# A change to a kernel

A Trainium2 kernel in raw Bass. Each change is traced through the code before it is run; then its result is given, and at the end why.

## The inputs

From the reference program:

~~~python
kernel_name = 'mk_xattn_ffn_d2_seqx_r8_d050d2'
~~~

The reference program's inputs, by name, type and shape:

~~~text
x: float32 [16, 128, 128]
ctx_1024: float32 [16, 128, 128]
fside_BxSx4_0: float32 [16, 128, 4]
L0_xattn_Wq: float32 [1024, 128]
L0_xattn_bq: float32 [1024]
L0_xattn_Wk: float32 [1024, 128]
L0_xattn_bk: float32 [1024]
L0_xattn_Wv: float32 [1024, 128]
L0_xattn_bv: float32 [1024]
L0_xattn_Wo: float32 [128, 1024]
L0_xattn_bo: float32 [128]
L0_xattn_Wg: float32 [16, 8]
L0_xattn_bg: float32 [16]
L0_ffn_w1: float32 [512, 128]
L0_ffn_b1: float32 [512]
L0_ffn_w2: float32 [128, 512]
L0_ffn_b2: float32 [128]
L1_xattn_igate_kernel: float32 [384, 8]
L1_xattn_igate_bias: float32 [8]
L1_xattn_fgate_kernel: float32 [384, 8]
L1_xattn_fgate_bias: float32 [8]
L1_ffn_router_w: float32 [128, 16]
L1_ffn_gate_w: float32 [16, 128, 64]
L1_ffn_up_w: float32 [16, 128, 64]
L1_ffn_down_w: float32 [16, 64, 128]
L1_ffn_shared_gate_w: float32 [128, 128]
L1_ffn_shared_up_w: float32 [128, 128]
L1_ffn_shared_down_w: float32 [128, 128]
~~~

## The kernel

This version passes the check below. Parts that the changes do not touch are left out, as marked.

~~~python
from contextlib import ExitStack
import math
import concourse.bass as bass
from concourse import mybir
F32 = mybir.dt.float32
BF16 = mybir.dt.bfloat16
F16 = mybir.dt.float16
ALU = mybir.AluOpType
ACT = mybir.ActivationFunctionType
AX = mybir.AxisListType
P = 128
B = 16
# ... lines 13 to 24 left out
H1 = 8
HW1 = P // H1
GH1 = H1 // 2
STACK = 3 * HW1
# ... lines 29 to 43 left out
def after(eng, sem, value):
    if isinstance(value, int) and value <= 0:
        return
    eng.wait_ge(sem, value)
class Order:
    def __init__(self, sem):
        self.eng, self.sem, self.n = None, sem, 0
    def on(self, eng):
        self.eng = eng
        return self
    def add(self, ins):
        self.n += 1
        ins.then_inc(self.sem, 1)
    def sync(self):
        self.eng.wait_ge(self.sem, self.n)
# ... lines 59 to 61 left out
def over_batches(eng, slots):
    for b in range(2):
        slots(b, b, 0)
    for half in range(2):
        with eng.Fori(0, 3) as i:
# ... lines 67 to 72 left out
def build(nc, T, out, stage):
    ctx = ExitStack()
    with ctx:
        def sb(name, shape, dt=F32, where=ctx):
            return where.enter_context(nc.sbuf_tensor(name, shape, dt))
        x_sb = sb("x_sb", [P, B, P])
        ctx_sb = sb("ctx_sb", [P, B, P])
        ctxT2 = sb("ctxT2", [P, 2, B, P], F16)
        ident = sb("ident", [P, P])
        identb = sb("identb", [P, P], BF16)
        bnst = sb("bnst", [P, B, 6])
        mv = sb("mv", [P, B, 2])
        rstd = sb("rstd", [P, B])
        steps = dict(dve=Order(ctx.enter_context(nc.semaphore("dve_order"))),
                     pool=Order(ctx.enter_context(nc.semaphore("pool_order"))),
                     asked=ctx.enter_context(nc.semaphore("sqrt_asked")),
                     shift=sb("ln_shift", [P, B]),
                     shift_ready=ctx.enter_context(nc.semaphore("ln_shift_ready")),
                     dve_xn=ctx.enter_context(nc.semaphore("dve_xn")),
# ... lines 92 to 94 left out
        later = dict(
# ... lines 96 to 105 left out
            moe_w2=sb("moe_w2", [P, 3, 2, NC, P], F16),
            rw2=sb("rw2", [P, 2, E1], F16),
            rowmax=sb("rowmax", [P, B, 1]),
            gk=sb("gk", [P, 3, 2, H1]),
            gb=sb("gb", [P, 2, H1]),
# ... lines 111 to 116 left out
            q_ready=ctx.enter_context(nc.semaphore("ffn_q_ready")),
        )
        for_attention = ExitStack()
        with for_attention:
            attention_phases(nc, T, sb, for_attention, x_sb, ctx_sb, ctxT2, ident, identb, bnst, mv, rstd,
                             later, steps)
        for name, shape, dt in (("order_i", [P, E1], mybir.dt.int32), ("desc", [P, E1], F32),
                                ("coefT", [P, B, P], BF16), ("spread", [P, EC, 2, FX], BF16)):
            later[name] = sb(name, shape, dt)
        with ExitStack() as for_mlstm:
            ahead = dict(
# ... lines 128 to 139 stand in the diff
                                ahead)
        if stage >= 4:
            with ExitStack() as scope:
                moe_phase(nc, sb, scope, x_sb, ident, identb, bnst, mv, rstd, steps, later, out)
        else:
            s_out = ctx.enter_context(nc.semaphore("s_out"))
            with nc.Block() as block:
                @block.sync
                def _(sp):
                    sp.dma_start(out.rearrange("b s d -> s b d"), x_sb[:]).then_inc(s_out, 16)
                    sp.wait_ge(s_out, 16)
def attention_phases(nc, T, sb, scope, x_sb, ctx_sb, ctxT2, ident, identb, bnst, mv, rstd, later, steps):
    buf = dict(
        xT2=sb("xT2", [P, 2, B, P], F16, scope),
        wT2=sb("wT2", [P, 3, 2, CH, P], F16, scope),
        woT=sb("woT", [P, CH, P], F32, scope),
        kron2=sb("kron2", [P, 2, H0, GN], F16, scope),
        spin=sb("spin", [P, B, P], F16, scope),
        spun=sb("spun", [P, 2, H0, P], F16, scope),
# ... lines 159 to 168 left out
        emb2=sb("emb2", [P, 2, 2, NG, P], F16, scope),
        vx2=sb("vx2", [P, 2, 2, H0, DK + 1], F16, scope),
    )
    with ExitStack() as prep:
        prepare_phase(nc, T, sb, prep, x_sb, ctx_sb, ctxT2, ident, identb, bnst, mv, rstd, steps, **buf)
    with ExitStack() as loop:
        attention_loop(nc, T, sb, loop, x_sb, ctxT2, identb, ident, bnst, mv, later, steps, **buf)
def prepare_phase(nc, T, sb, scope, x_sb, ctx_sb, ctxT2, ident, identb, bnst, mv, rstd, steps,
# ... lines 177 to 184 left out
    place = sb("place", [P, B, 4], F32, scope)
# ... lines 186 to 210 left out
    spin_hi = sb("spin_hi", [P, 2 * P], F16, scope)
    spin2 = sb("spin2", [P, 2 * P], F16, scope)
# ... lines 213 to 217 left out
    mix_hi = sb("mix_hi", [P, H0, TERMS], F16, scope)
    mix2 = sb("mix2", [P, H0, TERMS], F16, scope)
    mixer = sb("mixer", [P, H0, HALF, TERMS], F16, scope)
    spun_hi = sb("spun_hi", [P, 4, 4 * P], F16, scope)
# ... lines 222 to 227 left out
        sem(n) for n in ("x_in", "ctx_in", "wo_in", "box_in", "wgh_in", "bias_in"))
# ... lines 229 to 231 left out
        sem(n) for n in ("lnshift_ready", "xn_dve", "xn_act", "xn_pool"))
    boxes_ready, repeat_ready, kinds_ready, beta_psum, beta_ready, picked_psum, picked_read, sizes_ready = (
        sem(n) for n in ("boxes_ready", "repeat_ready", "kinds_ready", "beta_psum", "beta_ready", "picked_psum", "picked_read", "sizes_ready"))
    tr_psum, hi_ready, lo_ready, wo_ready = sem("tr_psum"), sem("hi_ready"), sem("lo_ready"), sem("wo_ready")
    dist_ready, square_ready, clip_ready, log_ready, frac_ready, wave_ready, emb_hi, bias_psum, biasT_ready, bo_psum = (
        sem(n) for n in ("dist_ready", "square_ready", "clip_ready", "log_ready", "frac_ready", "wave_ready",
                         "emb_hi", "bias_psum", "biasT_ready", "bo_psum"))
    phase_ready, sizes_psum, angle_ready, rounds_ready, spin_ready, spin_floor, spin_hi_ready, spin2_ready = (
        sem(n) for n in ("phase_ready", "sizes_psum", "angle_ready", "rounds_ready", "spin_ready", "spin_floor",
                         "spin_hi_ready", "spin2_ready"))
    wider_ready, wider_psum, mix_read, mix2_ready, mixer_ready, spun_psum, spun_hi_ready, spun_ready, wgp_ready = (
        sem(n) for n in ("wider_ready", "wider_psum", "mix_read", "mix2_ready", "mixer_ready", "spun_psum",
                         "spun_hi_ready", "spun_ready", "wgp_ready"))
    XN_ACT, XN_POOL = 1, 1
    XN_DVE = 4 - XN_ACT - XN_POOL
    def halves(n):
        if n < 4:
            return ctxT2[:, 0, 4 * n:4 * n + 4], ctxT2[:, 1, 4 * n:4 * n + 4], 1.0
# ... lines 250 to 261 left out
    def columns_of_places():
        return place[:, :, 0:2].unsqueeze(3).to_broadcast([P, B, 2, GN])
    def spun_bank(c):
        return psB[:, c % 4].rearrange("p (j h) m -> p j (h m)", j=2)
    with nc.Block() as block:
        @block.sync
        def _(sp):
            sp.dma_start(box[:], T["fside_BxSx4_0"].rearrange("b s c -> s b c")).then_inc(box_in, 16)
            sp.dma_start(x_sb[:], T["x"].rearrange("b s d -> s b d")).then_inc(x_in, 16)
            sp.dma_start(ctx_sb[:], T["ctx_1024"].rearrange("b s d -> s b d")).then_inc(ctx_in, 16)
            for k, name in enumerate(("L0_xattn_Wq", "L0_xattn_Wk", "L0_xattn_Wv")):
                sp.dma_start(raw[:, k], T[name].rearrange("(c p) d -> p c d", p=P)).then_inc(w_in[k], 16)
            sp.dma_start(raw[:, 3], T["L0_xattn_Wo"].rearrange("p (c d) -> p c d", d=P)).then_inc(wo_in, 16)
        @block.scalar
        def _(act):
            act.dma_start(wgh[:, 0:8], T["L0_xattn_Wg"]).then_inc(wgh_in, 16)
            with nc.allow_non_contiguous_dma(reason="16 words of bg, once"):
                act.dma_start(wgh[:, 8:9], T["L0_xattn_bg"].rearrange("(h o) -> h o", o=1)).then_inc(wgh_in, 16)
            nc.scalar.preload_act_table(ACT.Ln)
            act.wait_ge(boxes_ready, 1)
            nc.scalar.copy(half_of_kinds(0), columns_of_places()).then_inc(kinds_ready, 1)
            def beta_out(t):
                act.wait_ge(beta_psum, t + 1)
                nc.scalar.copy(beta[:, 4 * t:4 * t + 4], psB[:, t]).then_inc(beta_ready, 1)
# ... lines 286 to 296 left out
            def evacuate(n):
                act.wait_ge(tr_psum, n + 1)
                hi, _, up = halves(n)
# ... lines 300 to 304 left out
            def spun_high(c):
# ... lines 306 to 308 left out
                nc.scalar.copy(spun_hi[:, c % 4], psB[:, c % 4].rearrange("p a m -> p (a m)")
# ... lines 310 to 313 left out
            nc.scalar.activation(rstd[:], rstd[:], ACT.Sqrt).then_inc(steps["given"], 1)
# ... lines 315 to 324 left out
            for t in range(4):
                b = 4 * t + 3
                nc.scalar.activation(xn[:, b], x_sb[:, b], ACT.Identity, bias=lnshift[:, b:b + 1],
                                     scale=rstd[:, b:b + 1]).then_inc(xn_act, 1)
# ... lines 329 to 335 left out
            nc.scalar.copy(spin_hi[:], angle[:]).then_inc(spin_hi_ready, 1)
            nc.scalar.preload_act_table(ACT.Exp)
            act.wait_ge(wave_ready, 1)
            nc.scalar.copy(emb2[:, 0, 0], wave[:, 0]).then_inc(emb_hi, 1)
# ... lines 340 to 346 left out
        def _(pool):
# ... lines 348 to 374 left out
            for t in range(4):
                b = 4 * t + 2
                g.tensor_scalar(xn[:, b], x_sb[:, b], mv[:, b, 0:1], rstd[:, b:b + 1],
                                ALU.subtract, ALU.mult).then_inc(xn_pool, 1)
# ... lines 379 to 390 left out
        def _(dve):
# ... lines 392 to 463 left out
            v.tensor_scalar(rstd[:], mv[:, :, 1], LN_EPS, None, ALU.add).then_inc(steps["asked"], 1)
# ... lines 465 to 481 left out
            def low_half(n):
                dve.wait_ge(hi_ready, n + 1)
                hi, lo, up = halves(n)
                v.scalar_tensor_tensor(out=lo, in0=psT[:, n % 3], scalar=up, in1=hi, op0=ALU.mult,
                                       op1=ALU.subtract).then_inc(lo_ready, 1)
# ... lines 487 to 504 left out
            v.scalar_tensor_tensor(out=rounds[:], in0=rounds[:], scalar=ROUND, in1=turned[:], op0=ALU.subtract,
                                   op1=ALU.subtract).then_inc(rounds_ready, 1)
# ... lines 507 to 511 left out
            v.scalar_tensor_tensor(out=flat(whole[:].rearrange("p b g m -> p (b g) m")),
                                   in0=flat(whole[:].rearrange("p b g m -> p (b g) m")), scalar=ROUND,
                                   in1=flat(turns[:].rearrange("p b g m -> p (b g) m")), op0=ALU.subtract,
                                   op1=ALU.subtract).then_inc(frac_ready, 1)
            for t in range(4):
                for b in range(4 * t, 4 * t + XN_DVE):
                    v.tensor_scalar(xn[:, b], x_sb[:, b], mv[:, b, 0:1], rstd[:, b:b + 1],
                                    ALU.subtract, ALU.mult).then_inc(xn_dve, 1)
# ... lines 520 to 540 left out
        def _(pe):
# ... lines 542 to 565 left out
            nc.tensor.transpose(wgp_psum, wgk[:].rearrange("h k n -> h (k n)"),
                                ident[0:H0, 0:H0]).then_inc(wider_psum, 1)
# ... lines 568 to 589 left out
            nc.tensor.transpose(psA[:, 3, 0:3 * CH], biases[:], ident[0:3 * CH, 0:3 * CH]).then_inc(bias_psum, 1)
# ... lines 591 to 624 left out
def attention_loop(nc, T, sb, scope, x_sb, ctxT2, identb, ident, bnst, mv, later, steps,
# ... lines 626 to 645 left out
    qp_psum, q_ready, kp_psum, k_ready, vp_psum, vhi_ready, v_ready = (
        sem(n) for n in ("qp_psum", "q_ready", "kp_psum", "k_ready", "vp_psum", "vhi_ready", "v_ready"))
    max_psum, negmax_ready, score_psum, prob_ready, geo_psum, gprob_ready, gphi_ready, gplo_ready = (
        sem(n) for n in ("max_psum", "negmax_ready", "score_psum", "prob_ready", "geo_psum", "gprob_ready",
                         "gphi_ready", "gplo_ready"))
    pv_psum, rsum_ready, att_ready, attT_psum, attT_ready, op_psum, x1_ready, stat_ready = (
        sem(n) for n in ("pv_psum", "rsum_ready", "att_ready", "attT_psum", "attT_ready", "op_psum",
                         "x1_ready", "stat_ready"))
    dist_ready, square_ready, clip_ready, log_ready, turns_ready, whole_ready, frac_ready = (
        sem(n) for n in ("geo_dist_ready", "geo_square_ready", "geo_clip_ready", "geo_log_ready", "geo_turns_ready", "geo_whole_ready",
                         "geo_frac_ready"))
# ... lines 657 to 671 left out
    with nc.Block() as block:
        @block.sync
        def _(sp):
            ffn_in, moe_in, moe_w = later["ffn_in"], later["moe_in"], later["moe_w"]
            sp.dma_start(later["w1"][:], T["L0_ffn_w1"].rearrange("(c p) d -> p c d", p=P)).then_inc(ffn_in, 16)
            sp.dma_start(later["w2"][:], T["L0_ffn_w2"].rearrange("p (c d) -> p c d", d=P)).then_inc(ffn_in, 16)
            with nc.allow_non_contiguous_dma(reason="640 words of biases, once"):
                sp.dma_start(later["b1"][:], T["L0_ffn_b1"].rearrange("(c p) -> p c", p=P)).then_inc(ffn_in, 16)
                sp.dma_start(later["b2"][:], T["L0_ffn_b2"].rearrange("(p o) -> p o", o=1)).then_inc(ffn_in, 16)
            sp.dma_start(later["rw"][:], T["L1_ffn_router_w"]).then_inc(moe_in, 16)
            for k, name in enumerate(("gate", "up")):
                sp.dma_start(moe_w[:, k, 0:EC].rearrange("p c (two f) -> p (c two) f", two=2),
                             T[f"L1_ffn_{name}_w"].rearrange("e p f -> p e f")).then_inc(moe_in, 16)
                sp.dma_start(moe_w[:, k, EC], T[f"L1_ffn_shared_{name}_w"]).then_inc(moe_in, 16)
            sp.dma_start(moe_w[:, 2, 0:EC], T["L1_ffn_down_w"].rearrange("e f d -> (e f) d")
                         .rearrange("(c p) d -> p c d", p=P)).then_inc(moe_in, 16)
            sp.dma_start(moe_w[:, 2, EC], T["L1_ffn_shared_down_w"]).then_inc(moe_in, 16)
        @block.gpsimd
        def _(pool):
# ... lines 691 to 693 left out
            def low_emb(g, par):
                pool.wait_ge(emb_hi, g)
                gated()
                nc.gpsimd.tensor_tensor(emb2[:, par, 1], wave[:, par], emb2[:, par, 0],
                                        ALU.subtract).then_inc(emb_lo_odd if par else emb_lo_even, 2)
            def low_gprob(b, u):
                pool.wait_ge(gphi_ready, UN * b + u + 1)
                gated()
                nc.gpsimd.tensor_tensor(gprob2[:, u % 2, 1], gprob[:, u % 2], gprob2[:, u % 2, 0],
                                        ALU.subtract).then_inc(gplo_ready, 1)
# ... lines 704 to 865 left out
        def _(act):
# ... lines 867 to 872 left out
            def v_hi(b, par, half):
                act.wait_ge(vp_psum, 2 * b + half + 1)
                after(act, pv_psum, UN * (b - 1))
                nc.scalar.copy(vx2[:, par, 0, 8 * half:8 * half + 8, 0:DK],
                               aux[half][:].rearrange("p a m -> p (a m)").rearrange("p (h e) -> p h e", e=DK)
                               ).then_inc(vhi_ready, 1)
            def attT_out(b, half, frm):
                act.wait_ge(attT_psum, 2 * b + half + 1)
                after(act, op_psum, b)
                nc.scalar.copy(attT[:, 4 * half:4 * half + 4], aux[frm][:]).then_inc(attT_ready, 1)
            def gprob_hi(b, u):
                act.wait_ge(gprob_ready, UN * b + u + 1)
                after(act, pv_psum, UN * b + u - 1)
                nc.scalar.copy(gprob2[:, u % 2, 0], gprob[:, u % 2]).then_inc(gphi_ready, 1)
# ... lines 887 to 900 left out
            def high_emb(g, par):
                after(act, wave_ready, g - 1)
                after(act, geo_psum, UN * (g - 1))
                nc.scalar.copy(emb2[:, par, 0], wave[:, par]).then_inc(emb_hi, 1)
# ... lines 905 to 954 left out
        def _(dve):
# ... lines 956 to 980 left out
            def v_lo(b, par, half):
                dve.wait_ge(vhi_ready, 2 * b + half + 1)
                v.tensor_tensor(vx2[:, par, 1, 8 * half:8 * half + 8, 0:DK],
                                aux[half][:].rearrange("p a m -> p (a m)").rearrange("p (h e) -> p h e", e=DK),
                                vx2[:, par, 0, 8 * half:8 * half + 8, 0:DK], ALU.subtract).then_inc(v_ready, 1)
            def residual(b):
                dve.wait_ge(op_psum, b + 1)
                dve.wait_ge(x_biased, 4)
                v.tensor_tensor(x_sb[:, b], x_sb[:, b], aux[0][:, 0], ALU.add).then_inc(x1_ready, 1)
                dve.wait_ge(x1_ready, b + 1)
                v.bn_stats(bnst[:, b], x_sb[:, b]).then_inc(stat_ready, 1)
                v.tensor_reduce(later["rowmax"][:, b], x_sb[:, b], AX.X, ALU.max).then_inc(max_ready, 1)
            def distance(g, par):
                after(dve, turns_ready, g - 3)
                after(dve, whole_ready, g - 3)
                for n in range(NG):
                    ins = v.tensor_scalar(arg[:, par, n], beta[:, g], alpha[:, g, n:n + 1], gamma[:, g, n:n + 1],
                                          ALU.subtract, ALU.mult)
# ... lines 999 to 1008 left out
            def fraction(g, par):
                dve.wait_ge(whole_ready, g - 1)
                dve.wait_ge(turns_ready, g - 1)
                v.scalar_tensor_tensor(out=flat(whole[:, par]), in0=flat(whole[:, par]), scalar=ROUND,
                                       in1=flat(turns[:, par]), op0=ALU.subtract,
                                       op1=ALU.subtract).then_inc(frac_ready, 1)
# ... lines 1015 to 1066 left out
            aggregate(v, steps["dve"].on(dve), mv, bnst, range(B - 1))
            residual(B - 1)
def quantise_weights(nc, dve, order, later, stage):
# ... lines 1070 to 1082 left out
    if stage == 2:
        order.sync()
        for w in (w1, w2):
            order.add(v.tensor_scalar(w[:], w[:], ROUND, -128.0, ALU.subtract, ALU.max))
# ... lines 1087 to 1097 left out
def aggregate(v, order, mv, bnst, rows):
    for b in rows:
        order.add(v.bn_aggr(mv[:, b], bnst[:, b]))
def layernorm_all(v, steps, count, order, dve, first, bnst, mv, rstd, eps=LN_EPS):
    aggregate(v, order, mv, bnst, range(first, B))
    order.sync()
    v.tensor_scalar(rstd[:], mv[:, :, 1], eps, None, ALU.add).then_inc(steps["asked"], 1)
    dve.wait_ge(steps["given"], count)
    order.then(v.reciprocal(rstd[:], rstd[:]))
    v.scalar_tensor_tensor(out=steps["shift"][:], in0=mv[:, :, 0], scalar=-1.0, in1=rstd[:], op0=ALU.mult,
                           op1=ALU.mult).then_inc(steps["shift_ready"], 1)
ACT_XN = 1
def dve_normalises(v, steps, t, xn, x_sb, mv, rstd):
    for b in range(4 * t, 4 * t + 4 - ACT_XN):
        v.tensor_scalar(xn[:, b], x_sb[:, b], mv[:, b, 0:1], rstd[:, b:b + 1],
                        ALU.subtract, ALU.mult).then_inc(steps["dve_xn"], 1)
def act_normalises(nc, act, steps, phase, xn, x_sb, rstd):
    act.wait_ge(steps["shift_ready"], phase)
    for b in range(B):
        if b % 4 >= 4 - ACT_XN:
            nc.scalar.activation(xn[:, b], x_sb[:, b], ACT.Identity, bias=steps["shift"][:, b:b + 1],
                                 scale=rstd[:, b:b + 1]).then_inc(steps["act_xn"], 1)
def wait_normalised(pe, steps, phase, t):
# ... lines 1121 to 1133 stand in the diff
    def sem(name):
        return scope.enter_context(nc.semaphore(name))
    q1, q2, b1, b2, ws, q_ready = (later[k] for k in ("q1", "q2", "b1", "b2", "ws", "q_ready"))
    q1T = sb("q1T", [P, FC, P], BF16, scope)
    q2T = sb("q2T", [P, FC, P], BF16, scope)
    sc1 = sb("sc1", [P, FC], F32, scope)
# ... lines 1140 to 1159 left out
        sem(n) for n in ("ffn_top_ready", "ffn_top_psum", "ffn_inv_ready", "ffn_qT_psum", "ffn_qT_ready",
                         "ffn_back_psum"))
    xT_psum, xf_ready, xq_ready, h_psum, hid_ready, sc1_ready = (
        sem(n) for n in ("ffn_xT_psum", "ffn_xf_ready", "ffn_xq_ready", "ffn_h_psum", "ffn_hid_ready",
                         "ffn_sc1_ready"))
    hr_ready, hq_ready, y_psum, sc2_ready, y_done = (
        sem(n) for n in ("ffn_hr_ready", "ffn_hq_ready", "ffn_y_psum", "ffn_sc2_ready", "ffn_y_done"))
    with nc.Block() as block:
        @block.sync
        def _(sp):
            gk, gb, w_in = later["gk"], later["gb"], later["gate_in"]
            for k, name in enumerate(("L1_xattn_igate", "L1_xattn_fgate")):
                with nc.allow_non_contiguous_dma(reason="small gate weights, once"):
                    sp.dma_start(gk[:, :, k], T[name + "_kernel"].rearrange("(s p) h -> p s h", p=P)).then_inc(w_in, 16)
                sp.dma_start(gb[:, k], T[name + "_bias"].rearrange("(o h) -> o h", o=1)
                             .to_broadcast([P, H1])).then_inc(w_in, 16)
            for place, part in enumerate((0, 0, 1)):
                stack_part(sp, ahead["kS"], ctxT2, place, part, ahead["kS_in"])
        @block.gpsimd
        def _(pool):
            order = steps["pool"].on(pool)
            pool.wait_ge(xq_ready, NT)
            nc.gpsimd.memset(ahead["rowW"][:], -1.0).then_inc(ahead["rows_set"], 1)
            nc.gpsimd.memset(ahead["rowX"][:], 1.0).then_inc(ahead["rows_set"], 1)
        @block.scalar
        def _(act):
            act.wait_ge(steps["asked"], 2)
            nc.scalar.activation(rstd[:], rstd[:], ACT.Sqrt).then_inc(steps["given"], 1)
            act.wait_ge(qT_psum, 1)
            nc.scalar.copy(q1T[:], psW[:, :, 0:P]).then_inc(qT_ready, 1)
            act_normalises(nc, act, steps, 1, xn, x_sb, rstd)
            act.wait_ge(qT_psum, 2)
            nc.scalar.copy(q2T[:], psW[:, :, 0:P]).then_inc(qT_ready, 1)
# ... lines 1193 to 1212 left out
            for t in range(NT):
                act.wait_ge(y_psum, t + 1)
                if t >= 2:
                    act.wait_ge(back_psum, t - 1)
                nc.scalar.activation(xf[:, t % 2], psY[t % 2][:], ACT.Identity, bias=sc2[:, 1:2],
                                     scale=sc2[:, 0:1]).then_inc(y_ready, 1)
# ... lines 1219 to 1224 stand in the diff
            order = steps["dve"].on(dve)
            def scales(k):
                dve.wait_ge(top_psum, k + 1)
                order.then(v.tensor_reduce(topall[:, k:k + 1], psR[:], AX.X, ALU.max))
                order.then(v.tensor_scalar(step[:, k:k + 1], topall[:, k:k + 1], Q_EPS, 1.0 / 255.0,
                                           ALU.max, ALU.mult))
# ... lines 1231 to 1233 left out
            layernorm_all(v, steps, 2, order, dve, B - 1, bnst, mv, rstd)
            rowmax = later["rowmax"][:].rearrange("p b o -> p (b o)")
            order.then(v.tensor_tensor(rowmax, rowmax, mv[:, :, 0], ALU.subtract))
            order.then(v.tensor_tensor(rowmax, rowmax, rstd[:], ALU.mult))
            v.tensor_reduce(top[:, 0:1], rowmax, AX.X, ALU.max).then_inc(top_ready, 1)
            for t in range(NT):
                dve_normalises(v, steps, t, xn, x_sb, mv, rstd)
                if t == 0:
                    scales(0)
            def quant_bias(bias, sc, rc):
# ... lines 1244 to 1246 left out
                order.then(v.tensor_scalar(bias, bias, ROUND, None, ALU.subtract))
                order.then(v.tensor_tensor(bias, bias, sc, ALU.mult))
            for t in range(NT):
                dve.wait_ge(xf_ready, t + 1)
                order.then(v.tensor_scalar(xf[:, t % 2], xf[:, t % 2], 255.0, ROUND, ALU.min, ALU.add))
                v.tensor_scalar(xq[:, TG * t:TG * t + TG].rearrange("p b d -> p (b d)"), xf[:, t % 2], ROUND,
                                None, ALU.subtract).then_inc(xq_ready, 1)
# ... lines 1254 to 1266 left out
            def whole(t):
                order.sync()
                dve.wait_ge(hr_ready, sum(BY_ACT[:t + 1]))
                v.tensor_scalar(hq[:, t], hid[:, t], ROUND, 255.0, ALU.subtract, ALU.min).then_inc(hq_ready, 1)
            def residual(t):
                dve.wait_ge(back_psum, t + 1)
                xs = x_sb[:, TG * t:TG * t + TG]
                v.tensor_tensor(xs, xs, psT[t % 2][:], ALU.add).then_inc(y_done, 1)
            def statistics(t):
                dve.wait_ge(y_done, t + 1)
                for b in range(TG * t, TG * t + TG):
                    order.add(v.bn_stats(bnst[:, b], x_sb[:, b]))
# ... lines 1279 to 1292 left out
            aggregate(v, order, mv, bnst, range(B - TG))
            statistics(NT - 1)
        @block.tensor
        def _(pe):
            mm_ = nc.tensor.matmul
            def widest(k):
                pe.wait_ge(top_ready, k + 1)
                mm_(psR[:], top[:, k:k + 1].to_broadcast([P, P]), ident[:], start=True,
                    stop=True).then_inc(top_psum, 1)
            for k, q in enumerate((q1, q2)):
# ... lines 1303 to 1305 left out
                for c in range(FC):
                    mm = nc.tensor.transpose(psW[:, c, 0:P], q[:, c], identb[:])
# ... lines 1308 to 1310 left out
            for t in range(NT):
# ... lines 1312 to 1314 left out
                for j in range(TG):
                    mm = nc.tensor.transpose(psT[t % 2][:, j], xn[:, TG * t + j], ident[:])
# ... lines 1317 to 1334 left out
            def turn_back(t):
# ... lines 1336 to 1338 left out
                for j in range(TG):
                    mm = nc.tensor.transpose(psT[t % 2][:, j], xf[:, t % 2, j * P:(j + 1) * P], ident[:])
# ... lines 1341 to 1346 left out
def mlstm_phase(nc, T, sb, scope, x_sb, ctx_sb, ctxT2, ident, identb, bnst, mv, rstd, steps, later, ahead):
    G = 2
    GH = H1 // G
    VW = HW1 + 1
# ... lines 1351 to 1356 left out
    qT2 = sb("qT2", [P, 2, B, P], F16, scope)
    gk, gb = later["gk"], later["gb"]
    gk2 = sb("gk2", [P, 2, 3, 2 * H1], F16, scope)
    gates = sb("gates", [P, 2, 2, 2, GH1, HALF], F32, scope)
    gb_turned = sb("gb_turned", [P, 2, H1], F32, scope)
# ... lines 1362 to 1366 left out
    gain = sb("gain", [P, P], F32, scope)
    peak = sb("peak", [P, P], F32, scope)
    guard = sb("guard", [P, P], F32, scope)
    peak3 = sb("peak3", [P, NSPLIT, P], BF16, scope)
    gain3 = sb("gain3", [P, NSPLIT, P], BF16, scope)
    gain_left = sb("gain_left", [P, P], F32, scope)
# ... lines 1373 to 1380 stand in the diff
    num = sb("num", [P, B, H1, VW], F32, scope)
    square = sb("square", [P, 2, H1, HW1], F32, scope)
    msq = sb("msq", [P, B, H1], F32, scope)
    factor = sb("factor", [P, B, H1], F32, scope)
    tmp = sb("tmp3", [P, B, H1], F32, scope)
    qS_in, qS_lo_in = sem("ml_qS_in"), sem("ml_qS_lo_in")
    peak_in, gain_in = sem("ml_peak_in"), sem("ml_gain_in")
    def place(b):
# ... lines 1389 to 1391 left out
    with ExitStack() as prep, nc.Block() as block:
        psT = [prep.enter_context(nc.psum_tensor(f"psMT{i}", [P, 4, P], F32)) for i in range(2)]
        psI = prep.enter_context(nc.psum_tensor("psMI", [P, B, 2, 2, GH1], F32))
        psF = prep.enter_context(nc.psum_tensor("psMF", [P, 2, P], F32))
        psE = prep.enter_context(nc.psum_tensor("psME", [P, P], F32))
        parts_ready, gain_parts = sem("ml_parts_ready"), sem("ml_gain_parts")
# ... lines 1398 to 1411 stand in the diff
                sp.dma_start(rows_of(rowX, part), peak3[:, part]).then_inc(peak_in, 16)
        @block.gpsimd
        def _(pool):
            order = steps["pool"].on(pool)
            g = nc.gpsimd
            order.add(g.memset(future[:], MASKED))
            order.add(g.memset(v2[:, 0, :, :, HW1:], 1.0))
            order.add(g.memset(v2[:, 1, :, :, HW1:], 0.0))
# ... lines 1420 to 1428 stand in the diff
            order.then(g.tensor_copy(gain3[:, 1], gain_left[:]))
            order.then(g.tensor_tensor(gain_left[:], gain_left[:], gain3[:, 1], ALU.subtract))
            g.tensor_copy(gain3[:, 2], gain_left[:]).then_inc(gain_parts, 1)
        @block.scalar
        def _(act):
            act.wait_ge(steps["asked"], 3)
            nc.scalar.activation(rstd[:], rstd[:], ACT.Sqrt).then_inc(steps["given"], 1)
            nc.scalar.preload_act_table(ACT.Exp)
            act_normalises(nc, act, steps, 2, xn, x_sb, rstd)
# ... lines 1438 to 1447 stand in the diff
            nc.scalar.activation(soft[:], soft[:], ACT.Ln, bias=1.0).then_inc(soft_ready, 1)
            nc.scalar.preload_act_table(ACT.Exp)
            act.wait_ge(guard_psum, 1)
            nc.scalar.activation(eguard[:].rearrange("p s r j c -> p (s r j c)"), psE[:], ACT.Exp,
                                 scale=-1.0).then_inc(eg_ready, 1)
            act.wait_ge(ahead["rows_set"], 2)
            act.wait_ge(gain_parts, 1)
            for part in range(NSPLIT):
                act.dma_start(rows_of(rowW, NSPLIT + part), gain3[:, part]).then_inc(gain_in, 16)
        @block.vector
        def _(dve):
# ... lines 1459 to 1463 left out
            v.scalar_tensor_tensor(out=gk2[:, 1], in0=flat_gk, scalar=W_UP, in1=gk2[:, 0], op0=ALU.mult,
                                   op1=ALU.subtract).then_inc(gk_ready, 1)
            order.then(v.tensor_copy(gb_turned[:].rearrange("p k (r j) -> p k r j", r=2),
                                     gb[:].rearrange("p k (j r) -> p k r j", r=2)))
            layernorm_all(v, steps, 3, order, dve, B - 4, bnst, mv, rstd)
            for t in range(4):
                dve_normalises(v, steps, t, xn, x_sb, mv, rstd)
            order.add(v.memset(zeros[:], 0.0))
            order.add(v.memset(ones[:], 1.0))
            for t in range(4):
                dve.wait_ge(qhi_ready, t + 1)
                v.tensor_tensor(qT2[:, 1, 4 * t:4 * t + 4], psT[t % 2][:], qT2[:, 0, 4 * t:4 * t + 4],
                                ALU.subtract).then_inc(qlo_ready, 1)
            dve.wait_ge(gate_psum, 1)
            for k in range(2):
                for odd in range(2):
                    v.scalar_tensor_tensor(out=gates[:, k, odd].rearrange("p r j c -> p c (r j)"),
                                           in0=psI[:, HALF * odd:HALF * odd + HALF, k].rearrange("p c r j -> p c (r j)"),
                                           scalar=1.0 / W_UP, in1=gb_turned[:, k].unsqueeze(1).to_broadcast([P, HALF, H1]),
# ... lines 1483 to 1485 left out
            v.scalar_tensor_tensor(out=soft[:], in0=low[:], scalar=-2.0, in1=psF[:, 1], op0=ALU.mult,
                                   op1=ALU.add).then_inc(abs_ready, 1)
            dve.wait_ge(soft_ready, 2)
            order.then(v.tensor_tensor(low[:], low[:], soft[:], ALU.subtract))
            order.then(v.tensor_tensor_scan(csum[:], ones[:], low[:], 0.0, ALU.mult, ALU.add))
            v.tensor_tensor(gain[:], psF[:, 0], csum[:], ALU.subtract).then_inc(gain_ready, 1)
            dve.wait_ge(gain_ready, 1)
            order.then(v.tensor_tensor_scan(peak[:], zeros[:], gain[:], MASKED, ALU.add, ALU.max))
            v.tensor_tensor(guard[:], csum[:], peak[:], ALU.add).then_inc(guard_ready, 1)
            dve.wait_ge(guard_ready, 1)
            for part in range(NSPLIT):
                v.tensor_copy(peak3[:, part], peak[:]).then_inc(parts_ready, 1)
                dve.wait_ge(parts_ready, part + 1)
                if part < NSPLIT - 1:
                    order.then(v.tensor_tensor(peak[:], peak[:], peak3[:, part], ALU.subtract))
        @block.tensor
        def _(pe):
            mm_ = nc.tensor.matmul
            def gate_products(b, s, src):
                for x_part, w_part in PARTS:
                    mm = mm_(psI[:, place(b)], src[:, x_part, b],
# ... lines 1507 to 1511 left out
            for b in range(B):
                for s in (1, 2):
                    gate_products(b, s, ctxT2)
            for t in range(4):
                wait_normalised(pe, steps, 2, t)
                if t >= 2:
                    pe.wait_ge(qlo_ready, t - 1)
                for j in range(4):
                    mm = nc.tensor.transpose(psT[t % 2][:, j], xn[:, 4 * t + j], ident[:])
                mm.then_inc(qT_psum, 1)
            pe.wait_ge(qlo_ready, 4)
            for b in range(B):
                mm = gate_products(b, 0, qT2)
            mm.then_inc(gate_psum, 1)
            pe.wait_ge(gates_ready, 4)
            for k in range(2):
                mm = nc.tensor.transpose(psF[:, k], gates[:, k].rearrange("p s r j c -> p (s r j c)"), ident[:])
            mm.then_inc(gatesT_psum, 1)
            pe.wait_ge(guard_ready, 1)
            nc.tensor.transpose(psE[:], guard[:], ident[:]).then_inc(guard_psum, 1)
    with ExitStack() as loop, nc.Block() as block:
        psA = [loop.enter_context(nc.psum_tensor(f"psMA{i}", [P, GH, P], F32)) for i in range(RING)]
        psS = [loop.enter_context(nc.psum_tensor(f"psMS{i}", [P, GH, P], F32)) for i in range(RING)]
        psN = [loop.enter_context(nc.psum_tensor(f"psMN{i}", [P, H1, VW], F32)) for i in range(2)]
        s_psum, a_psum, d_ready, c_ready, chi_ready, clo_ready, n_psum, n_ready = (
            sem(n) for n in ("ml_s_psum", "ml_a_psum", "ml_d_ready", "ml_c_ready", "ml_chi_ready", "ml_clo_ready",
                             "ml_n_psum", "ml_n_ready"))
        sq_ready, ms_ready, x_ready, y_ready = (sem(n) for n in ("ml_sq_ready", "ml_ms_ready", "ml_x_ready",
                                                                 "ml_y_ready"))
        def flat(a):
            return a.rearrange("p j n -> p (j n)")
        @block.gpsimd
# ... lines 1544 to 1549 stand in the diff
                    order.add(nc.gpsimd.iota(order_i[:], pattern=[[-1, E1]], base=E1, channel_multiplier=0))
                    order.add(nc.gpsimd.memset(spread[:], 0.0))
                if b == made_at[1]:
                    order.add(nc.gpsimd.memset(later["coefT"][:], 0.0))
                    order.sync()
                    nc.gpsimd.tensor_copy(later["desc"][:], order_i[:]).then_inc(later["moe_const"], 1)
                if b in made_at[2:]:
                    part = made_at.index(b) - 2
                    order.then(nc.gpsimd.affine_select(out=spread[:], in_=spread[:], compare_op=ALU.not_equal,
                                                       fill=1.0, base=-E1 * part,
# ... lines 1560 to 1562 left out
            for b in range(B):
                for g in range(G):
                    pool.wait_ge(chi_ready, G * b + g + 1)
                    nc.gpsimd.tensor_tensor(cmat2[:, b % 3, 1, g], cmat[:, b % 2, g], cmat2[:, b % 3, 0, g],
                                            ALU.subtract).then_inc(clo_ready, 1)
                routing_constants(b)
            for t in range(4):
                bs = slice(4 * t, 4 * t + 4)
                pool.wait_ge(y_ready, t + 1)
                nc.gpsimd.tensor_tensor(x_sb[:, bs], x_sb[:, bs], xn[:, bs], ALU.add).then_inc(x_ready, 1)
        @block.tensor
        def _(pe):
            mm_ = nc.tensor.matmul
            def exponents(b):
                for g in range(G):
                    n = G * b + g
                    after(pe, d_ready, n - RING + 1)
                    mm_(psA[n % RING][:], identb[:], future[:].unsqueeze(1).to_broadcast([P, GH, P]), start=True,
# ... lines 1581 to 1584 left out
                for j in range(GH):
                    for g in range(G):
                        at = 32 * (2 * (b % 2) + g)
                        mm = mm_(psA[(G * b + g) % RING][:, j], rowW[at:at + 2 * NSPLIT, j, b // 2],
                                 rowX[at:at + 2 * NSPLIT, j, b // 2], start=False, stop=(j == GH - 1),
                                 skip_group_check=True)
                        if j == GH - 1:
                            mm.then_inc(a_psum, 1)
            def scores(b):
                after(pe, c_ready, G * b + 1 - RING + 1)
                for j in range(GH):
                    for g in range(G):
                        at = 64 * g
                        mm = mm_(psS[(G * b + g) % RING][:, j], kS[at:at + STACK, j, b], qS[at:at + STACK, j, b],
                                 start=True, stop=True)
                        if j == GH - 1:
                            mm.then_inc(s_psum, 1)
            def values(b):
                pe.wait_ge(clo_ready, G * b + G)
                after(pe, n_ready, b - 1)
                for h in range(H1):
                    for c_part, v_part in PARTS:
                        mm = mm_(psN[b % 2][:, h], cmat2[:, b % 3, c_part, h % 2, h // 2], v2[:, v_part, b, h],
                                 start=(h == 0 and c_part + v_part == 0), stop=(h == H1 - 1 and c_part == 1),
                                 skip_group_check=True)
                mm.then_inc(n_psum, 1)
            pe.wait_ge(qS_in, 16 * 4 * GH)
            pe.wait_ge(qS_lo_in, 16 * 2 * GH)
            pe.wait_ge(ahead["kS_in"], 16 * 6 * GH)
# ... lines 1614 to 1621 left out
        def _(act):
# ... lines 1623 to 1628 left out
            def high(b, g):
                act.wait_ge(c_ready, G * b + g + 1)
                after(act, n_psum, b - 2)
                nc.scalar.copy(cmat2[:, b % 3, 0, g], cmat[:, b % 2, g]).then_inc(chi_ready, 1)
            def sums(b):
                act.wait_ge(n_psum, b + 1)
                nc.scalar.copy(num[:, b], psN[b % 2][:]).then_inc(n_ready, 1)
# ... lines 1636 to 1646 left out
        def _(dve):
            v = nc.vector
            def weigh(b, g):
# ... lines 1650 to 1653 left out
                v.scalar_tensor_tensor(out=flat(cmat[:, b % 2, g]), in0=flat(psS[n % RING][:]), scalar=HW1 ** -0.5,
                                       in1=flat(decay[:, g]), op0=ALU.mult, op1=ALU.mult).then_inc(c_ready, 1)
            def squares(b):
# ... lines 1657 to 1659 left out
                v.tensor_tensor(square[:, par], num[:, b, :, 0:HW1], num[:, b, :, 0:HW1],
# ... lines 1661 to 1664 left out
            def low_weights(n):
                raw, hi, lo = expert_halves(later)[n]
                dve.wait_ge(later["moe_hi"], n + 1)
                v.scalar_tensor_tensor(out=lo, in0=raw, scalar=W_UP, in1=hi, op0=ALU.mult,
                                       op1=ALU.subtract).then_inc(later["moe_lo"], 1)
# ... lines 1670 to 1684 left out
            total = num[:, :, :, HW1]
# ... lines 1686 to 1695 left out
            v.tensor_scalar(tmp[:], tmp[:], 1.0 / HW1, 1e-6, ALU.mult, ALU.add).then_inc(steps["asked"], 1)
# ... lines 1697 to 1699 left out
            def statistics(t):
                dve.wait_ge(x_ready, t + 1)
                for b in range(4 * t, 4 * t + 4):
                    order.add(v.bn_stats(bnst[:, b], x_sb[:, b]))
            for t in range(4):
                bs = slice(4 * t, 4 * t + 4)
                v.tensor_tensor(xn[:, bs].rearrange("p b (h e) -> p b h e", h=H1), num[:, bs, :, 0:HW1],
                                factor[:, bs].unsqueeze(3).to_broadcast([P, 4, H1, HW1]),
# ... lines 1708 to 1711 left out
            aggregate(v, order, mv, bnst, range(B - 4))
            statistics(3)
def moe_phase(nc, sb, scope, x_sb, ident, identb, bnst, mv, rstd, steps, later, out):
# ... lines 1715 to 1728 left out
    xT2 = sb("xTe2", [P, 2, B, P], F16, scope)
# ... lines 1730 to 1738 left out
    inter2 = sb("inter2", [P, RING, 2, TG * P], F16, scope)
# ... lines 1740 to 1749 left out
        sem(n) for n in ("moe_xT_psum", "moe_xhi_ready", "moe_xlo_ready", "moe_r_psum",
                         "moe_shifted", "moe_exp_ready"))
# ... lines 1752 to 1754 left out
        sem(n) for n in ("moe_gu_psum", "moe_g_ready", "moe_prod_ready", "moe_c_psum", "moe_inter_ready",
                         "moe_hi_ready", "moe_lo_ready", "moe_down_done", "moe_y_ready", "moe_stored"))
# ... lines 1757 to 1764 left out
    with nc.Block() as block:
        @block.sync
        def _(sp):
            for t in range(NT):
                sp.wait_ge(y_ready, t + 1)
                sp.dma_start(out[TG * t:TG * t + TG].rearrange("b s d -> s b d"),
                             x_sb[:, TG * t:TG * t + TG]).then_inc(stored, 16)
            sp.wait_ge(stored, 16 * NT)
        @block.gpsimd
        def _(pool):
# ... lines 1775 to 1777 left out
            def shared_low(t):
                pool.wait_ge(sh_hi, t + 1)
                nc.gpsimd.tensor_tensor(sh_inter2[:, t, 1], sh_inter[:, t], sh_inter2[:, t, 0],
                                        ALU.subtract).then_inc(sh_lo, 1)
            def low(n):
                ring = n % RING
                pool.wait_ge(hi_ready, n + 1)
                nc.gpsimd.tensor_tensor(inter2[:, ring, 1], inter[:, ring], inter2[:, ring, 0],
                                        ALU.subtract).then_inc(lo_ready, 1)
# ... lines 1787 to 1797 left out
        def _(act):
            act.wait_ge(steps["asked"], 5)
            nc.scalar.activation(rstd[:], rstd[:], ACT.Sqrt).then_inc(steps["given"], 1)
            nc.scalar.preload_act_table(ACT.Exp)
            act_normalises(nc, act, steps, 3, xn, x_sb, rstd)
            for t in range(NT):
                act.wait_ge(xT_psum, t + 1)
                nc.scalar.copy(xT2[:, 0, TG * t:TG * t + TG], turned(t)).then_inc(xhi_ready, 1)
# ... lines 1806 to 1808 left out
            def shared(t):
                act.wait_ge(gu_psum, t + 1)
                nc.scalar.activation(sh_g[:, t], psG[t % BANKS][:], ACT.Silu, scale=1.0 / W_UP)
                nc.scalar.copy(sh_u[:, t], psU[t % BANKS][:]).then_inc(sh_read, 1)
            def shared_high(t):
                act.wait_ge(sh_made, t + 1)
                nc.scalar.copy(sh_inter2[:, t, 0], sh_inter[:, t]).then_inc(sh_hi, 1)
            def coefT_out(t):
                act.wait_ge(coef_psum, t + 1)
                nc.scalar.copy(flat(coefT[0:K3, TG * t:TG * t + TG]), coef_bank(t)).then_inc(coefT_ready, 1)
# ... lines 1819 to 1823 left out
            def high(n):
# ... lines 1825 to 1827 left out
                nc.scalar.copy(inter2[:, n % RING, 0], inter[:, n % RING]).then_inc(hi_ready, 1)
# ... lines 1829 to 1847 left out
        def _(dve):
# ... lines 1849 to 1853 left out
            for t in range(NT):
                dve.wait_ge(xhi_ready, t + 1)
                v.tensor_tensor(xT2[:, 1, TG * t:TG * t + TG], turned(t), xT2[:, 0, TG * t:TG * t + TG],
                                ALU.subtract).then_inc(xlo_ready, 1)
# ... lines 1858 to 2012 left out
~~~

## The check

Each version is built for the chip and then run in the instruction-level simulator with its race detector on. The run must end, and the outputs must be finite and agree with the reference within bounds. A version can fail by a data race, a semaphore race, a deadlock, NaN or inf, wrong values, a read of memory that it has not written, or a refusal by the build. The simulator fills memory that was never written with NaN and refuses most reads of bytes that still belong to an earlier tile.

## Change 1, to the kernel above

~~~diff
--- before.py
+++ after.py
@@ -128,12 +128,14 @@
                 kS=sb("kS", [P, GH1, B, P], F16, for_mlstm),
                 rowW=sb("rowW", [P, GH1, HALF, P], BF16, for_mlstm),
                 rowX=sb("rowX", [P, GH1, HALF, P], BF16, for_mlstm),
+                v2=sb("v2", [P, 2, B, H1, HW1 + 1], F16, for_mlstm),
                 kS_in=for_mlstm.enter_context(nc.semaphore("ml_kS_in")),
                 rows_set=for_mlstm.enter_context(nc.semaphore("ml_rows_set")),
             )
             if stage >= 2:
                 with ExitStack() as scope:
-                    ffn_phase(nc, T, sb, scope, x_sb, ctxT2, ident, identb, bnst, mv, rstd, steps, later, ahead)
+                    ffn_phase(nc, T, sb, scope, x_sb, ctx_sb, ctxT2, ident, identb, bnst, mv, rstd, steps, later,
+                              ahead)
             if stage >= 3:
                 with ExitStack() as scope:
                     mlstm_phase(nc, T, sb, scope, x_sb, ctx_sb, ctxT2, ident, identb, bnst, mv, rstd, steps, later,
@@ -1121,13 +1123,13 @@
     groups = B // 4 * (phase - 1) + t + 1
     pe.wait_ge(steps["dve_xn"], (4 - ACT_XN) * groups)
     pe.wait_ge(steps["act_xn"], ACT_XN * groups)
-def stack_part(eng, dest, halves, place, part, sem):
-    for c in range(GH1):
+def stack_part(eng, dest, halves, place, part, sem, chunks=range(GH1)):
+    for c in chunks:
         for a in range(2):
             row = HW1 * (2 * c + a)
             at = 64 * a + HW1 * place
             eng.dma_start(dest[at:at + HW1, c], halves[row:row + HW1, part]).then_inc(sem, 16)
-def ffn_phase(nc, T, sb, scope, x_sb, ctxT2, ident, identb, bnst, mv, rstd, steps, later, ahead):
+def ffn_phase(nc, T, sb, scope, x_sb, ctx_sb, ctxT2, ident, identb, bnst, mv, rstd, steps, later, ahead):
     TG = 4
     NT = B // TG
     BY_ACT = (2, 2, 2, FC)
@@ -1219,6 +1221,7 @@
             act.wait_ge(later["moe_in"], 16 * 7)
             for raw, hi, _ in expert_halves(later):
                 nc.scalar.activation(hi, raw, ACT.Copy, scale=W_UP).then_inc(later["moe_hi"], 1)
+            nc.scalar.copy(ahead["v2"][:, 0, :, :, 0:HW1], ctx_sb[:].rearrange("p b (h e) -> p b h e", h=H1))
         @block.vector
         def _(dve):
             v = nc.vector
@@ -1373,8 +1376,7 @@
     eguard = sb("eguard", [P, 2, 2, GH1, HALF], F32, scope)
     future = sb("future", [P, P], BF16, scope)
     qS = sb("qS", [P, GH, B, P], F16, scope)
-    kS, rowW, rowX = ahead["kS"], ahead["rowW"], ahead["rowX"]
-    v2 = sb("v2", [P, 2, B, H1, VW], F16, scope)
+    kS, rowW, rowX, v2 = ahead["kS"], ahead["rowW"], ahead["rowX"], ahead["v2"]
     decay = sb("decay", [P, G, GH, P], F32, scope)
     cmat = sb("cmat", [P, 2, G, GH, P], F32, scope)
     cmat2 = sb("cmat2", [P, 3, 2, G, GH, P], F16, scope)
@@ -1398,14 +1400,14 @@
         qT_psum, qhi_ready, qlo_ready, gk_ready, gate_psum, gates_ready, gatesT_psum = (
             sem(n) for n in ("ml_qT_psum", "ml_qhi_ready", "ml_qlo_ready", "ml_gk_ready", "ml_gate_psum",
                              "ml_gates_ready", "ml_gatesT_psum"))
-        abs_ready, soft_ready, gain_ready, guard_ready, guard_psum, eg_ready, vhi_ready = (
+        abs_ready, soft_ready, gain_ready, guard_ready, guard_psum, eg_ready = (
             sem(n) for n in ("ml_abs_ready", "ml_soft_ready", "ml_gain_ready", "ml_guard_ready",
-                             "ml_guard_psum", "ml_eg_ready", "ml_vhi_ready"))
+                             "ml_guard_psum", "ml_eg_ready"))
         @block.sync
         def _(sp):
             sp.wait_ge(qhi_ready, 4)
             stack_part(sp, qS, qT2, 0, 0, qS_in)
-            stack_part(sp, qS, qT2, 2, 0, qS_in)
+            stack_part(sp, qS, qT2, 2, 0, qS_in, range(0, GH - 2))
             sp.wait_ge(parts_ready, NSPLIT)
             sp.wait_ge(ahead["rows_set"], 2)
             for part in range(NSPLIT):
@@ -1420,9 +1422,8 @@
             order.sync()
             order.add(g.affine_select(out=future[:], in_=future[:], compare_op=ALU.is_gt, fill=0.0,
                                       base=0, pattern=[[-1, P]], channel_multiplier=1))
-            pool.wait_ge(vhi_ready, 1)
-            order.add(g.tensor_tensor(v2[:, 1, :, :, 0:HW1], ctx_sb[:].rearrange("p b (h e) -> p b h e", h=H1),
-                                      v2[:, 0, :, :, 0:HW1], ALU.subtract))
+            pool.wait_ge(qlo_ready, 4)
+            stack_part(pool, qS, qT2, 1, 1, qS_lo_in)
             pool.wait_ge(gain_ready, 1)
             order.then(g.tensor_copy(gain3[:, 0], gain[:]))
             order.then(g.tensor_tensor(gain_left[:], gain[:], gain3[:, 0], ALU.subtract))
@@ -1438,10 +1439,8 @@
             for t in range(4):
                 act.wait_ge(qT_psum, t + 1)
                 nc.scalar.copy(qT2[:, 0, 4 * t:4 * t + 4], psT[t % 2][:]).then_inc(qhi_ready, 1)
-            nc.scalar.copy(v2[:, 0, :, :, 0:HW1],
-                           ctx_sb[:].rearrange("p b (h e) -> p b h e", h=H1)).then_inc(vhi_ready, 1)
-            act.wait_ge(qlo_ready, 4)
-            stack_part(act, qS, qT2, 1, 1, qS_lo_in)
+            act.wait_ge(qhi_ready, 4)
+            stack_part(act, qS, qT2, 2, 0, qS_in, range(GH - 2, GH))
             act.wait_ge(abs_ready, 1)
             nc.scalar.activation(soft[:], soft[:], ACT.Exp, scale=-1.0).then_inc(soft_ready, 1)
             act.wait_ge(soft_ready, 1)
@@ -1544,6 +1543,8 @@
         def _(pool):
             order = steps["pool"].on(pool)
             made_at = (2, 4, 6, 8, 10)
+            order.add(nc.gpsimd.tensor_tensor(v2[:, 1, :, :, 0:HW1], ctx_sb[:].rearrange("p b (h e) -> p b h e", h=H1),
+                                              v2[:, 0, :, :, 0:HW1], ALU.subtract))
             def routing_constants(b):
                 spread, order_i = later["spread"], later["order_i"]
                 if b == made_at[0]:
~~~

### Trace

1. The diff, hunk by hunk.
 - `build`: `v2` [P, 2, 16, 8, 17] F16 joins `ahead`, in `for_mlstm`; `ctx_sb` is passed to `ffn_phase`.
 - `stack_part` gains `chunks=range(GH1)`; the `ffn_phase` signature gains `ctx_sb`.
 - `ffn_phase`, scalar: a last instruction copies `ctx_sb` to `v2[:, 0, :, :, 0:HW1]`, with no increment.
 - `mlstm_phase`: `v2` comes from `ahead`.
 - Prep: `ml_vhi_ready` is gone. The SP stack of place 2 covers `range(0, GH - 2)`.
 - Prep, gpsimd: the low half of `v2` is removed; a wait on `qlo_ready` and the place 1 stack on `qS_lo_in` come in.
 - Prep, scalar: the high copy and the place 1 stack leave; a wait on `qhi_ready` and place 2 chunks `range(GH - 2, GH)` come in.
 - Loop, gpsimd: the low half of `v2` becomes the first instruction, counted in `pool_order`.

2. Space and names. `v2` takes 2·16·8·17·2 = 8704 bytes per partition. In mlstm it was already allocated, so that total is unchanged. In the ffn phase it is additional, but the other ffn buffers are left out, so the total cannot be formed. The shape is equal, since VW = HW1 + 1 = 17. The new tuple has six names on the left (`abs_ready` to `eg_ready`) and six strings. `vhi_ready` of the attention loop is a separate local. The new default `range(GH1)` is evaluated at module level, where `GH1 = H1 // 2` = 4 is already defined.

3. Counts on `qS_in`. GH = 8 // 2 = 4. SP place 0: c = 0..3, a = 0, 1, so 8 DMAs. SP place 2: c = 0, 1, so 4. ACT place 2: c = 2, 3, so 4. The total is 16 DMAs, or 256. PE waits for `16 * 4 * GH` = 256, which is every increment, so no partial count from one queue can satisfy it. `qS_lo_in`: Pool issues 8 DMAs, 128; PE waits for `16 * 2 * GH` = 128. No other printed wait reads either semaphore.

4. Do the stacks overlap? Destination rows start at `64 * a + 16 * place`. With a = 0: place 0 gives 0:16, place 1 gives 16:32, place 2 gives 32:48. With a = 1: 64:80, 80:96, 96:112. Place 2 is divided by chunk, 0 and 1 against 2 and 3. The pieces are disjoint, and STACK = 48 is filled from both bases. The last chunk, c = 3, a = 1, reads rows 112:128, inside the tensor.

5. Sources of the stacks. ACT reads `qT2[:, 0]`, written by its own four copies, each with `.then_inc(qhi_ready, 1)`. A DMA on the ACT queue is not ordered with ACT's datapath by issue alone, but `act.wait_ge(qhi_ready, 4)` demands all four completions. Pool reads `qT2[:, 1]`, written by DVE with `.then_inc(qlo_ready, 1)` four times, and `pool.wait_ge(qlo_ready, 4)` covers them. Both ends are F16, so there is no cast; plain SBUF copies may be issued on either queue according to the Trainium skill's page on DMA. Dim 0 alone steps partitions.

6. Can the new Pool wait close a cycle? `qlo_ready` 4 needs DVE's subtractions, which need `qhi_ready` and PE's transposes, which need the normalised rows. For those, DVE needs `given` from ACT. None of these waits on Pool's later work. The rows set by Pool belong to the ffn phase. After the stack, Pool waits for `gain_ready`, which DVE reaches through `abs_ready`, `soft_ready` and PE's gate products. ACT, after its four stack DMAs, waits for `abs_ready`, with no dependence on Pool. Only ACT's end waits for Pool through `gain_parts`, after `eg_ready`. No cycle appears.

7. Removed Pool instruction and its order count. Both its `add` and its place in prep go together. The first later `order.then(g.tensor_copy(gain3[:, 0], gain[:]))` counts from the same object, so `n` and the semaphore still agree. The `affine_select` on `future` remains counted. In the loop, the new `order.add` raises both again, and the `order.sync()` at b = 4 waits for a value that includes it.

8. High half of `v2`. The writer is now ACT in the ffn block. The source `ctx_sb` is in the outer scope, and no printed line writes it after its load. Does a missing increment leave the copy unordered with Pool's read in the loop block? Two block ends lie between. Independently, the page on PSUM says ScalarE's queue is strict FIFO; later ACT instructions carry increments, such as `soft_ready`, which leads to DVE's `gain_ready`, on which Pool waits before entering the loop. Either path puts the copy first.

9. Ones and zeros columns. Pool's memsets write `v2[:, 0, :, :, HW1:]` and `v2[:, 1, :, :, HW1:]`, element 16 of each row of 17. The ACT copy writes 0:16 and no longer runs in the same block. These memsets do not erase the high half. The low half's column 16 is also set in prep, outside the new instruction's output.

10. Low half against PE. The new `tensor_tensor` writes `v2[:, 1, :, :, 0:16]` with an increment only of `pool_order`, and PE never waits for that. Does `values(0)` read it early? PE does `pe.wait_ge(clo_ready, G * b + G)`: at b = 0 it wants 2, at b = 7 it wants 16, at b = 15 it wants 32. Every `clo_ready` increment comes from a Pool `tensor_tensor` issued after the `v2` one. The GPSIMD page of the Trainium skill warns that consecutive Pool instructions are not a barrier between cores. It also says that each core starts N+1 after its share of N, and that completion needs all eight cores with writes landed. Hence completion of the first `cmat2` low half implies that each core has gone through its share of `v2`. That warning concerns a Pool instruction reading another core's partitions, which does not happen here: the subtraction keeps each partition to itself.

11. The page on PSUM calls the Pool queue strict FIFO, so the wait at 2 is a sound edge for PE. A detector that refused such an edge would demand a separate wait; how it treats Pool completions is not settled by the text. Printed code relies on the same kind of edge on another engine: `sh_g` on ACT is followed only by the increment of `sh_read`. That is supporting evidence, not the closing fact.

12. Pool neighbours in the loop. The new instruction precedes the wait on `chi_ready`, so it delays the ring but needs nothing from it. ACT's `high(b, g)` waits on `n_psum` of b - 2, PE's `values` waits on `clo_ready`, and Pool reaches that after a finite instruction. Operands are SBUF only, F32 minus F16 to F16, legal for Pool. Later `spread` and `order_i` writes touch other buffers.

13. Weighing. Counts, chunk ranges, sources and dependencies all agree. The riskiest new access is PE's read of `v2[:, 1]` in `values(0)`, closed by `pe.wait_ge(clo_ready, G * b + G)` with Pool's order. Remaining doubts are the detector's view of that implied edge and 8704 more bytes in the ffn phase. The forecast is a pass.

Verdict before the run: it passes the check (chance of passing: 86 in 100).

### Result

The version passed the check. It also gave the right result on a Trainium2 chip.

## Why change 1 passed

A near version failed with a data race:

~~~text
RaceCondition: Single-core race (core 0)
READ(qT2) without proper synchronization with prior op WRITE(qT2) which is Activation instruction #491, but this READ is only synchronized with Activation instructions through #490. The current op is SDMA packets on HWDGE queue of Activation (qActDynamicHW) engines 0,1,2,3,4,5,6,7,8,9,10,11,12,13,14,15 (#2 on engine 0).
Prior Instruction I-5112 : ACT TensorCopy wait:S[ml_qT_psum]>=3 out=[dt.float16@qT2_set+1024:[[4096, 128], [1, 512]]] in=[dt.float32@psMT0_set:[[512, 128], [1, 512]]]  update:S[ml_qhi_ready]++1
[cut]
~~~

From that version to this one:

~~~diff
--- before.py
+++ after.py
@@ -1440,4 +1440,5 @@
                 act.wait_ge(qT_psum, t + 1)
                 nc.scalar.copy(qT2[:, 0, 4 * t:4 * t + 4], psT[t % 2][:]).then_inc(qhi_ready, 1)
+            act.wait_ge(qhi_ready, 4)
             stack_part(act, qS, qT2, 2, 0, qS_in, range(GH - 2, GH))
             act.wait_ge(abs_ready, 1)
~~~

The easiest place to break was the move of the chunk 2 and 3 DMAs of place 2 to ACT, the engine that also writes their source `qT2[:, 0]`. A DMA issued on ACT's queue does not wait for ACT's earlier compute to finish. The line that holds is `act.wait_ge(qhi_ready, 4)`, because the four copies each carry `.then_inc(qhi_ready, 1)`.

The near version differs only by lacking that line, and its message names the pair: a READ of `qT2` by the Activation HWDGE queue against Activation instruction #491, I-5112. That copy waits for `ml_qT_psum` 3 and writes at +1024, so it is t = 2. The READ was covered only through #490. Likely source of that partial cover: ACT's wait for `qT_psum` 4 implies PE's `pe.wait_ge(qlo_ready, t - 1)` with t = 3, hence the second copy, but not the third or fourth.

The rule comes from the message.

The rest holds by count: 8 + 4 + 4 DMAs give 256 on `qS_in`, and 8 give 128 on `qS_lo_in`. Pool's place 1 stack has `pool.wait_ge(qlo_ready, 4)`. PE's read of the moved `v2` low half is covered by `clo_ready`, incremented by later Pool instructions.

The trace in hindsight. The forecast was right. Step 5 decided it: it named the ACT queue hazard and the wait that closes it, exactly the near version's fault. Step 11's "Printed code relies on the same kind of edge" rested on left-out lines: the reader of `sh_g` is not printed. Step 2 left the ffn space total open; the build settles that it fits. The pass also settles step 11's doubt: the detector accepted the route through later Pool increments. The message adds what step 5 did not work out: cover reached the second copy only.

To carry over. When DMAs move to the queue of the engine that computes their source, check for a wait that covers that engine's own completions, or an explicit drain, up to the last producing instruction, before the first DMA.
